# Later placement of the per-tile table evacuation in the ScalarE stream of the setup block

A Trainium2 kernel in raw Bass, reviewed for correctness before it was run.

## The reference

~~~python
import numpy as np
import jax
import jax.numpy as jnp
def _softmax(x, axis=-1):
    return jax.nn.softmax(x, axis=axis)
def _gelu(x):
    return jax.nn.gelu(x, approximate=True)
def _silu(x):
    return jax.nn.silu(x)
def _sigmoid(x):
    return jax.nn.sigmoid(x)
def _layernorm(x, axis=-1, eps=1e-05):
    m = jnp.mean(x, axis=axis, keepdims=True)
    v = jnp.var(x, axis=axis, keepdims=True)
    return (x - m) / jnp.sqrt(v + eps)
def _scatter_add(tgt, idx, src, axis=0):
    return tgt.at[idx].add(src)
def _segment_sum(src, seg, n):
    return jax.ops.segment_sum(src, seg, n)
kernel_name = 'mk_gnn_preln_d1_gnn_r32_4bff94'
def setup_inputs(seed: int=0):
    np.random.seed(seed)
    _w = jnp.asarray
    def _rec_inputs():
        import jax
        import jax.numpy as jnp
        _gk = jax.random.key(seed)
        x = -1.686e-05 + 1 * jax.random.normal(jax.random.fold_in(_gk, 1), (3125, 160), jnp.float32)
        _s = jax.random.randint(jax.random.fold_in(_gk, 2), (25000,), 0, 3125, jnp.int32)
        _d = jax.random.randint(jax.random.fold_in(_gk, 3), (25000,), 0, 3125, jnp.int32)
        _loop = jnp.arange(3125, dtype=jnp.int32)
        src = jnp.concatenate([_s, _d, _loop])
        dst = jnp.concatenate([_d, _s, _loop])
        _o = jnp.argsort(dst, stable=True)
        src = src[_o]
        dst = dst[_o]
        edge_attr_4 = -0.000107899 + 1.00008 * jax.random.normal(jax.random.fold_in(_gk, 11), (53125, 4), jnp.float32)
        edge_attr_8 = jax.random.uniform(jax.random.fold_in(_gk, 12), (53125, 8), jnp.float32, 0.0, 1)
        return (x, src, dst, edge_attr_4, edge_attr_8)
    x, src, dst, edge_attr_4, edge_attr_8 = _rec_inputs()
    def _L0_gnn_setup():
        import jax, jax.numpy as jnp
        import numpy as np
        N = 50000
        E = 25000
        MUL0 = 64
        MUL1 = 32
        NB = 8
        HID = 64
        WNUM = MUL0 + MUL0 + MUL1 + MUL1
        D_IN = MUL0 + 3 * MUL1
        AVG_DEG = E / N
        key = jax.random.key(seed)
        ks = jax.random.split(key, 16)
        p = lambda i, s: jax.random.normal(ks[i], s, jnp.float32)
        return {'node_features': p(0, (N, D_IN)), 'edge_sh': p(1, (E, 4)), 'edge_embed': jax.random.uniform(ks[2], (E, NB), jnp.float32), 'W1_s': p(3, (MUL0, MUL0)), 'W1_v': p(4, (MUL1, MUL1)), 'fc_w1': p(5, (NB, HID)), 'fc_b1': jnp.zeros((HID,), jnp.float32), 'fc_w2': p(6, (HID, WNUM)) * 0.1, 'fc_b2': jnp.zeros((WNUM,), jnp.float32), 'W2_s': p(7, (96, 96)), 'W2_v': p(8, (96, MUL1)), 'Wsc_s': p(9, (MUL0, 96)), 'Wsc_v': p(10, (MUL1, MUL1)), 'edge_index': jax.random.randint(ks[11], (2, E), 0, N)}
    _L0_gnn_all = _L0_gnn_setup()
    _L0_gnn_in = {k: v for k, v in _L0_gnn_all.items() if k in ('W1_s', 'W1_v', 'fc_w1', 'fc_b1', 'fc_w2', 'fc_b2', 'W2_s', 'W2_v', 'Wsc_s', 'Wsc_v')}
    del _L0_gnn_all
    return {'x': x, 'src': src, 'dst': dst, 'edge_attr_4': edge_attr_4, 'edge_attr_8': edge_attr_8, 'L0_gnn_W1_s': _L0_gnn_in['W1_s'], 'L0_gnn_W1_v': _L0_gnn_in['W1_v'], 'L0_gnn_fc_w1': _L0_gnn_in['fc_w1'], 'L0_gnn_fc_b1': _L0_gnn_in['fc_b1'], 'L0_gnn_fc_w2': _L0_gnn_in['fc_w2'], 'L0_gnn_fc_b2': _L0_gnn_in['fc_b2'], 'L0_gnn_W2_s': _L0_gnn_in['W2_s'], 'L0_gnn_W2_v': _L0_gnn_in['W2_v'], 'L0_gnn_Wsc_s': _L0_gnn_in['Wsc_s'], 'L0_gnn_Wsc_v': _L0_gnn_in['Wsc_v']}
def reference(x, src, dst, edge_attr_4, edge_attr_8, L0_gnn_W1_s, L0_gnn_W1_v, L0_gnn_fc_w1, L0_gnn_fc_b1, L0_gnn_fc_w2, L0_gnn_fc_b2, L0_gnn_W2_s, L0_gnn_W2_v, L0_gnn_Wsc_s, L0_gnn_Wsc_v):
    import jax
    import jax.numpy as jnp
    def _L0_gnn_ref(node_features, edge_sh, edge_embed, W1_s, W1_v, fc_w1, fc_b1, fc_w2, fc_b2, W2_s, W2_v, Wsc_s, Wsc_v, edge_index):
        import jax, jax.numpy as jnp
        import numpy as np
        N = 50000
        E = 25000
        MUL0 = 64
        MUL1 = 32
        NB = 8
        HID = 64
        WNUM = MUL0 + MUL0 + MUL1 + MUL1
        D_IN = MUL0 + 3 * MUL1
        AVG_DEG = E / N
        n = node_features.shape[0]
        s = node_features[:, :MUL0]
        v = node_features[:, MUL0:].reshape(n, MUL1, 3)
        xs = s @ W1_s / np.sqrt(MUL0)
        xv = jnp.einsum('nmc,mk->nkc', v, W1_v) / np.sqrt(MUL1)
        src, dst = (edge_index[0], edge_index[1])
        sh0 = edge_sh[:, 0]
        sh1 = edge_sh[:, 1:4]
        w = jax.nn.silu(edge_embed @ fc_w1 + fc_b1) @ fc_w2 + fc_b2
        w_ss = w[:, :MUL0]
        w_sv = w[:, MUL0:2 * MUL0]
        w_vs = w[:, 2 * MUL0:2 * MUL0 + MUL1]
        w_vv = w[:, 2 * MUL0 + MUL1:]
        xs_e = xs[src]
        xv_e = xv[src]
        m0_a = w_ss * xs_e * sh0[:, None]
        m1_a = (w_sv * xs_e)[:, :, None] * sh1[:, None, :]
        m1_b = w_vs[:, :, None] * xv_e * sh0[:, None, None]
        m0_b = w_vv * jnp.einsum('emc,ec->em', xv_e, sh1) / np.sqrt(3.0)
        msg = jnp.concatenate([m0_a, m0_b, m1_a.reshape(-1, MUL0 * 3), m1_b.reshape(-1, MUL1 * 3)], axis=1)
        agg = jax.ops.segment_sum(msg, dst, num_segments=n) / np.sqrt(AVG_DEG)
        agg_s = agg[:, :96]
        agg_v = agg[:, 96:].reshape(n, 96, 3)
        out_s = agg_s @ W2_s / np.sqrt(96.0)
        out_v = jnp.einsum('nmc,mk->nkc', agg_v, W2_v) / np.sqrt(96.0)
        out_s = out_s + s @ Wsc_s / np.sqrt(MUL0)
        out_v = out_v + jnp.einsum('nmc,mk->nkc', v, Wsc_v) / np.sqrt(MUL1)
        scalars = jax.nn.silu(out_s[:, :MUL0])
        gates = jax.nn.silu(out_s[:, MUL0:MUL0 + MUL1])
        gated = out_v * gates[:, :, None]
        feats = jnp.concatenate([scalars, gated.reshape(n, MUL1 * 3)], axis=1)
        return node_features + feats
    edge_index = jnp.stack([src, dst])
    h = jnp.maximum(_layernorm(x, axis=-1), 0.0)
    x = x + _L0_gnn_ref(h, edge_attr_4, edge_attr_8, L0_gnn_W1_s, L0_gnn_W1_v, L0_gnn_fc_w1, L0_gnn_fc_b1, L0_gnn_fc_w2, L0_gnn_fc_b2, L0_gnn_W2_s, L0_gnn_W2_v, L0_gnn_Wsc_s, L0_gnn_Wsc_v, edge_index)
    return x
_drawn_inputs = setup_inputs
def setup_inputs(seed=0):
    import zlib
    import numpy as np
    out = dict(_drawn_inputs(seed))
    spreads = {'L0_gnn_fc_b1': (0.0, 0.1), 'L0_gnn_fc_b2': (0.0, 0.1)}
    factors = {}
    for name, (base, spread) in spreads.items():
        noise = np.random.default_rng([zlib.crc32(name.encode()), seed]).standard_normal(out[name].shape)
        drawn = base * np.exp(spread * noise) if base else spread * noise
        out[name] = jnp.asarray(drawn.astype(out[name].dtype))
    for name, factor in factors.items():
        out[name] = (out[name] * factor).astype(out[name].dtype)
    return out
~~~

## The kernel before

This version deadlocked:

~~~text
DeadlockException: Deadlock detected!
simulate(): machine quiescent with 37 timeline(s) still parked — deadlock:
  core 0 I-162: parked on SemWait { wait: SyncWait { sync_type: semaphore, id: 116, ant_name: Some("s_tabps"), wait_mode: sem_ge_imm, wait_value: Some(1), wait_reg: None }, receive_overhead_ns: 8 }
  core 0 I-163: parked on DeviceAcquire { device: Engine { engine: Activation, component: WAIT_STAGE }, role: OTHER, parts: DeviceParts { mask: 65535, mode: 0 } }
  core 0 I-164: parked on DeviceAcquire { device: Engine { engine: Activation, component: WAIT_STAGE }, role: OTHER, parts: DeviceParts { mask: 65535, mode: 0 } }
  core 0 I-166: parked on DeviceAcquire { device: Engine { engine: Activation, component: WAIT_STAGE }, role: OTHER, parts: DeviceParts { mask: 65535, mode: 0 } }
  core 0 I-167: parked on DeviceAcquire { device: Engine { engine: Activation, component: WAIT_STAGE }, role: OTHER, parts: DeviceParts { mask: 65535, mode: 0 } }
  core 0 I-168: parked on DeviceAcquire { device: Engine { engine: Activation, component: WAIT_STAGE }, role: OTHER, parts: DeviceParts { mask: 65535, mode: 0 } }
  core 0 I-170: parked on DeviceAcquire { device: Engine { engine: Activation, component: WAIT_STAGE }, role: OTHER, parts: DeviceParts { mask: 65535, mode: 0 } }
  core 0 I-171: parked on DeviceAcquire { device: Engine { engine: Activation, component: WAIT_STAGE }, role: OTHER, parts: DeviceParts { mask: 65535, mode: 0 } }
[cut]
~~~

~~~python
from contextlib import ExitStack
import concourse.bass as bass
from concourse import mybir
F32 = mybir.dt.float32
I32 = mybir.dt.int32
ALU = mybir.AluOpType
ACT = mybir.ActivationFunctionType
AX = mybir.AxisListType
N = 3125
E = 53125
D = 160
S0, V0, NC = 64, 32, 3
VD = V0 * NC
NB, HID, WN = 8, 64, 192
TE = 128
QT = 4
NQ = -(-E // (TE * QT))
NT = NQ * QT
EP = NT * TE
SLOTS = 4
NI = NQ // SLOTS
WIN = 16
AC = 5
NTN = 125
NN = N // NTN
EPS = 1e-5
assert NI * SLOTS == NQ and NN * NTN == N
def build(nc, x, src_t, dst_t, dst_q, sh_t, emb_t, w1s, w1v, fc1, fb1, fc2, fb2, w2s, w2v, wscs, wscv, out):
    ctx = ExitStack()
    with ctx:
        def sb(name, shape, dt=F32):
            return ctx.enter_context(nc.sbuf_tensor(name, shape, dt))
        def sem(name):
            return ctx.enter_context(nc.semaphore(name))
        x_sb = sb("x_sb", [NTN, NN, D])
        h_sb = sb("h_sb", [NTN, NN, D])
        hT1 = sb("hT1", [128, NN, NTN])
        hT2 = sb("hT2", [V0, NN, NTN])
        stats = sb("stats", [NTN, NN, 6])
        meanvar = sb("meanvar", [NTN, NN, 2])
        rstd = sb("rstd", [NTN, NN])
        nmr = sb("nmr", [NTN, NN])
        eps = sb("eps", [NTN, 1])
        ident = sb("ident", [128, 128])
        tab = sb("tab", [NTN, 5, D])
        wt1 = sb("wt1", [128, D])
        wt2 = sb("wt2", [V0, V0])
        wsc1 = sb("wsc1", [128, WN])
        wsc2 = sb("wsc2", [V0, V0])
        wbc = sb("wbc", [128, WN])
        wa = sb("wa", [128, 96])
        fc1_sb = sb("fc1_sb", [NB + 1, HID])
        fc2_sb = sb("fc2_sb", [HID + 1, WN])
        src_sb = sb("src_sb", [128, NT], I32)
        dst_sb = sb("dst_sb", [128, NT], I32)
        dstrel = sb("dstrel", [128, NT + QT])
        sh_sb = sb("sh_sb", [128, NT + QT, 4])
        minb = sb("minb", [128, NT])
        iota = sb("iota", [128, WIN, 4])
        dq = sb("dq", [NQ, QT, TE], I32)
        dmin = sb("dmin", [NQ, QT])
        dmax = sb("dmax", [NQ, QT])
        spread = sb("spread", [NQ, QT])
        base = sb("base", [1, NT])
        base_i = sb("base_i", [1, NT], I32)
        spreadrow = sb("spreadrow", [1, NT])
        widest = sb("widest", [1, 1])
        widest_i = sb("widest_i", [1, 1], I32)
        idx = sb("idx", [128, SLOTS, QT], I32)
        gath = sb("gath", [128, SLOTS, QT, D])
        emb = sb("emb", [NB + 1, SLOTS, QT * TE])
        hid = sb("hid", [HID + 1, 2, QT * TE])
        P = sb("P", [128, 2, QT, 2 * D])
        S = sb("S", [128, 2, QT, WIN, 4])
        agg = sb("agg", [128, (N + WIN) * AC])
        act_o = sb("act_o", [NTN, 4, 96])
        res = sb("res", [NTN, 4, D])
        ps = ctx.enter_context(nc.psum_tensor("ps", [128, 8, 512], F32))
        table = nc.dram_tensor("table", [N, D], F32, kind="Internal").ap()
        dmin_d = nc.dram_tensor("dmin_d", [NQ, QT], F32, kind="Internal").ap()
        spread_d = nc.dram_tensor("spread_d", [NQ, QT], F32, kind="Internal").ap()
        agg_v = agg[:, 0:N * AC].rearrange("p (n c) -> p n c", c=AC)
        xv = x.rearrange("(t p) d -> p t d", p=NTN)
        outv = out.rearrange("(t p) d -> t p d", p=NTN)
        def vec(ap):
            return ap.rearrange("p (m c) -> p c m", c=NC)
        s_x, s_emb0, s_idx, s_dq, s_w, s_zero = (sem("s_" + n) for n in ("x", "emb0", "idx", "dq", "w", "zero"))
        s_eps, s_ident, s_iota, s_ones = (sem("s_" + n) for n in ("eps", "ident", "iota", "ones"))
        s_stat, s_std, s_rstd, s_h, s_hT, s_hTsb = (sem("s_" + n) for n in ("stat", "std", "rstd", "h", "hT", "hTsb"))
        s_tabps, s_tabsb, s_scaled, s_dve = (sem("s_" + n) for n in ("tabps", "tabsb", "scaled", "dve"))
        s_tabw = [sem(f"s_tabw{i}") for i in range(5)]
        s_mm, s_mmout, s_mmb, s_mmrow, s_spread = (sem("s_" + n) for n in ("mm", "mmout", "mmb", "mmrow", "spread"))
        WZERO = 4
        wloads = [
            (wt1[0:S0, 0:S0], w1s), (wt1[64:96, 64:96], w1v), (wt1[96:128, 96:128], w1v), (wt2[:, :], w1v),
            (wsc1[0:S0, 0:96], wscs), (wsc1[64:96, 96:128], wscv), (wsc1[96:128, 128:160], wscv), (wsc2[:, :], wscv),
            (wa[0:S0, :], w2s[0:S0, :]), (wa[64:128, 0:V0], w2v[0:S0, :]),
            (wbc[0:32, 96:128], w2v[S0:96, :]), (wbc[32:64, 128:160], w2v[S0:96, :]),
            (wbc[64:96, 160:192], w2v[S0:96, :]), (wbc[96:128, 0:96], w2s[S0:96, :]),
            (fc1_sb[0:NB, :], fc1), (fc1_sb[NB:NB + 1, :], fb1),
            (fc2_sb[0:HID, :], fc2), (fc2_sb[HID:HID + 1, :], fb2),
        ]
        WIDE = [(0, 2), (2, 4)]
        with nc.Block() as block:
            @block.sync
            def _(sp):
                sp.dma_start(x_sb[:, 0:NN, :], xv).then_inc(s_x, 16)
                sp.wait_ge(s_zero, 1)
                for dst, w in wloads:
                    sp.dma_start(dst, w).then_inc(s_w, 16)
                for t in range(NN):
                    sp.wait_ge(s_tabsb, t + 1)
                    sp.dma_start(table[t * NTN:(t + 1) * NTN, :], tab[:, t % 5, :]).then_inc(s_tabw[t % 5], 16)
                for i in range(5):
                    sp.wait_ge(s_tabw[i], 16 * 5)
            @block.gpsimd
            def _(pool):
                nc.gpsimd.memset(ident[:, :], 0.0).then_inc(s_ident, 1)
                pool.wait_ge(s_ident, 1)
                nc.gpsimd.affine_select(out=ident[:, :], in_=ident[:, :], compare_op=ALU.not_equal, fill=1.0, base=0,
                                        pattern=[[-1, 128]], channel_multiplier=1).then_inc(s_ident, 1)
                nc.gpsimd.iota(iota[:, :, :], pattern=[[1, WIN], [0, 4]], base=0, channel_multiplier=0,
                               allow_small_or_imprecise_dtypes=True).then_inc(s_iota, 1)
                nc.gpsimd.memset(hid[:, :, :], 1.0)
                nc.gpsimd.memset(emb[:, :, :], 1.0)
                nc.gpsimd.memset(agg[:, :], 0.0).then_inc(s_ones, 1)
                pool.wait_ge(s_iota, 1)
                pool.wait_ge(s_ones, 1)
            @block.scalar
            def _(act):
                def table_rows(t):
                    act.wait_ge(s_tabps, t + 1)
                    if t >= 5:
                        act.wait_ge(s_tabw[t % 5], 16 * (t // 5))
                    nc.scalar.copy(tab[:, t % 5, :], ps[0:NTN, 4 + t % 2, 0:D]).then_inc(s_tabsb, 1)
                act.dma_start(dq[:, :, :], dst_q).then_inc(s_dq, 16)
                act.dma_start(src_sb[:, :], src_t).then_inc(s_idx, 16)
                act.dma_start(dst_sb[:, :], dst_t).then_inc(s_idx, 16)
                act.dma_start(sh_sb[:, :, :], sh_t).then_inc(s_idx, 16)
                act.wait_ge(s_mm, 1)
                act.dma_start(dmin_d, dmin[:, :]).then_inc(s_mmout, 16)
                act.dma_start(spread_d, spread[:, :]).then_inc(s_mmout, 16)
                act.wait_ge(s_mmout, 32)
                flat = dmin_d.rearrange("q t -> (q t)").unsqueeze(0)
                act.dma_start(minb[:, :], flat.broadcast_to([128, NT])).then_inc(s_mmb, 16)
                act.dma_start(base[:, :], flat).then_inc(s_mmb, 16)
                act.dma_start(spreadrow[:, :], spread_d.rearrange("q t -> (q t)").unsqueeze(0)).then_inc(s_mmb, 16)
                act.wait_ge(s_eps, 1)
                for t in range(NN):
                    if t % 5 == 0:
                        act.wait_ge(s_stat, t // 5 + 1)
                        nc.scalar.activation(rstd[:, t:t + 5], meanvar[:, t:t + 5, 1], ACT.Sqrt,
                                             bias=eps[:, 0:1]).then_inc(s_std, 1)
                        act.wait_ge(s_rstd, t // 5 + 1)
                    r, m = rstd[:, t:t + 1], nmr[:, t:t + 1]
                    nc.scalar.activation(h_sb[:, t, 0:S0], x_sb[:, t, 0:S0], ACT.Relu, bias=m, scale=r)
                    nc.scalar.activation(h_sb[:, t, S0:D].rearrange("p (c m) -> p c m", c=NC), vec(x_sb[:, t, S0:D]),
                                         ACT.Relu, bias=m, scale=r).then_inc(s_h, 1)
                    if t >= 1:
                        table_rows(t - 1)
                table_rows(NN - 1)
            @block.vector
            def _(dve):
                def h_columns(t):
                    dve.wait_ge(s_hT, t + 1)
                    nc.vector.tensor_copy(hT1[:, t, :], ps[:, t % 2, 0:NTN])
                    nc.vector.tensor_copy(hT2[:, t, :], ps[0:V0, 2 + t % 2, 0:NTN]).then_inc(s_hTsb, 1)
                chain = [0]
                def link(ins):
                    chain[0] += 1
                    ins.then_inc(s_dve, 1)
                    dve.wait_ge(s_dve, chain[0])
                nc.vector.memset(wt1[:, :], 0.0)
                nc.vector.memset(wsc1[:, :], 0.0)
                nc.vector.memset(wbc[:, :], 0.0)
                nc.vector.memset(eps[:, :], EPS).then_inc(s_eps, 1)
                link(nc.vector.memset(wa[:, :], 0.0))
                nc.vector.memset(dstrel[:, NT:], 0.0).then_inc(s_zero, 1)
                dve.wait_ge(s_dq, 16)
                nc.vector.tensor_reduce(dmin[:, :], dq[:, :, :], AX.X, ALU.min)
                link(nc.vector.tensor_reduce(dmax[:, :], dq[:, :, :], AX.X, ALU.max))
                nc.vector.tensor_tensor(spread[:, :], dmax[:, :], dmin[:, :], ALU.subtract).then_inc(s_mm, 1)
                dve.wait_ge(s_x, 16)
                for g in range(NN // 5):
                    sl = slice(5 * g, 5 * g + 5)
                    for t in range(5 * g, 5 * g + 5):
                        ins = nc.vector.bn_stats(stats[:, t, :], x_sb[:, t, :])
                    link(ins)
                    for t in range(5 * g, 5 * g + 5):
                        ins = nc.vector.bn_aggr(meanvar[:, t, :], stats[:, t, :])
                    ins.then_inc(s_stat, 1)
                    dve.wait_ge(s_std, g + 1)
                    link(nc.vector.reciprocal(rstd[:, sl], rstd[:, sl]))
                    nc.vector.scalar_tensor_tensor(nmr[:, sl], meanvar[:, sl, 0], -1.0, rstd[:, sl],
                                                   ALU.mult, ALU.mult).then_inc(s_rstd, 1)
                    if g == 0:
                        dve.wait_ge(s_w, 16 * len(wloads))
                        a, b = S0 ** -0.5, V0 ** -0.5
                        c = (2.0 / 96.0) ** 0.5
                        for ap, k in ((wt1[0:64, :], a), (wt1[64:128, :], b), (wt2[:, :], b), (wsc1[0:64, :], a),
                                      (wsc1[64:128, :], b), (wsc2[:, :], b), (wa[:, :], c), (wbc[0:96, :], c),
                                      (wbc[96:128, :], c * 3.0 ** -0.5)):
                            ins = nc.vector.tensor_scalar_mul(ap, ap, k)
                        ins.then_inc(s_scaled, 1)
                    if g >= 1:
                        for t in range(5 * g - 5, 5 * g):
                            h_columns(t)
                for t in range(NN - 5, NN):
                    h_columns(t)
                dve.wait_ge(s_idx, 48)
                dve.wait_ge(s_mmb, 48)
                link(nc.vector.scalar_tensor_tensor(dstrel[:, 0:NT], dst_sb[:, :], float(WIN), minb[:, :],
                                                    ALU.add, ALU.subtract))
                nc.vector.tensor_scalar_add(base[:, :], base[:, :], -float(WIN))
                link(nc.vector.tensor_reduce(widest[:, :], spreadrow[:, :], AX.X, ALU.max))
                nc.vector.tensor_scalar_add(widest_i[:, :], widest[:, :], 1.0).then_inc(s_spread, 1)
                dve.wait_ge(s_spread, 1)
            @block.tensor
            def _(pe):
                pe.wait_ge(s_ident, 2)
                for t in range(NN + 1):
                    if t < NN:
                        pe.wait_ge(s_h, t + 1)
                        if t >= 2:
                            pe.wait_ge(s_hTsb, t - 1)
                        nc.tensor.transpose(ps[:, t % 2, 0:NTN], h_sb[:, t, 0:128], ident[0:NTN, 0:NTN])
                        nc.tensor.transpose(ps[0:V0, 2 + t % 2, 0:NTN], h_sb[:, t, 128:D],
                                            ident[0:NTN, 0:NTN]).then_inc(s_hT, 1)
                    if t >= 1:
                        u = t - 1
                        if u == 0:
                            pe.wait_ge(s_scaled, 1)
                        pe.wait_ge(s_hTsb, u + 1)
                        if u >= 2:
                            pe.wait_ge(s_tabsb, u - 1)
                        nc.tensor.matmul(ps[0:NTN, 4 + u % 2, 0:128], hT1[:, u, :], wt1[:, 0:128],
                                         start=True, stop=True)
                        nc.tensor.matmul(ps[0:NTN, 4 + u % 2, 128:D], hT2[:, u, :], wt2[:, :],
                                         start=True, stop=True).then_inc(s_tabps, 1)
        p_emb = [sem(f"p_emb{u}") for u in range(SLOTS)]
        p_gath = [sem(f"p_gath{u}") for u in range(SLOTS)]
        p_idx, p_hidps, p_hid, p_w, p_prod, p_S, p_out, p_agg, p_win = (
            sem("p_" + n) for n in ("idx", "hidps", "hid", "w", "prod", "S", "out", "agg", "win"))
        pass_sems = p_emb + p_gath + [p_idx, p_hidps, p_hid, p_w, p_prod, p_S, p_out, p_agg, p_win]
        def hid_ps(u):
            return ps[0:HID, u % 2, :]
        def w_ps(u):
            return ps[:, 2 + 2 * (u % 2):4 + 2 * (u % 2), :].rearrange("p b (j w) -> p (b j) w", j=2)
        def out_ps(u):
            return ps[:, 6 + u % 2, 0:QT * WIN * AC].rearrange("p (j n c) -> p j n c", j=QT, c=AC)
        end = nc.values_load(widest_i[0:1, 0:1], min_val=1, max_val=N,
                             skip_runtime_bounds_check_because="dst lies in [0, N)")
        def passes():
            with nc.Block() as block:
                @block.sync
                def _(sp):
                    def step(i, u):
                        q = i * SLOTS + u
                        if not (isinstance(i, int) and i == 0):
                            sp.wait_ge(p_hidps, q - SLOTS + 1)
                        sp.dma_start(emb[0:NB, u, :],
                                     emb_t[:, bass.ds(q * (QT * TE), QT * TE)]).then_inc(p_emb[u], 16)
                    for u in range(SLOTS):
                        step(0, u)
                    with sp.Fori(1, NI) as i:
                        for u in range(SLOTS):
                            step(i, u)
                @block.gpsimd
                def _(pool):
                    def step(i, u):
                        q = i * SLOTS + u
                        if not (isinstance(i, int) and i == 0):
                            pool.wait_ge(p_prod, q - SLOTS + 1)
                        nc.gpsimd.tensor_copy(idx[:, u, :], src_sb[:, bass.ds(q * QT, QT)]).then_inc(p_idx, 1)
                        pool.wait_ge(p_idx, q + 1)
                        nc.gpsimd.nop(nofuse=True)
                        for j in range(QT):
                            nc.gpsimd.indirect_dma_start(
                                gath[:, u, j, :], None, table,
                                bass.IndirectOffsetOnAxis(ap=idx[:, u, j:j + 1], axis=0)).then_inc(p_gath[u], 16)
                    for u in range(SLOTS):
                        step(0, u)
                    with pool.Fori(1, NI) as i:
                        for u in range(SLOTS):
                            step(i, u)
                @block.scalar
                def _(act):
                    def step(i, u):
                        q = i * SLOTS + u
                        act.wait_ge(p_hidps, q + 1)
                        if not (isinstance(i, int) and q < 2):
                            act.wait_ge(p_w, q - 1)
                        nc.scalar.activation(hid[0:HID, u % 2, :], hid_ps(u), ACT.Silu).then_inc(p_hid, 1)
                    for u in range(SLOTS):
                        step(0, u)
                    with act.Fori(1, NI) as i:
                        for u in range(SLOTS):
                            step(i, u)
                @block.vector
                def _(dve):
                    nc.vector.tensor_scalar_add(dstrel[:, 0:NT], dstrel[:, 0:NT], -float(WIN))
                    nc.vector.tensor_scalar(base[:, :], base[:, :], float(WIN), float(N - 1),
                                            ALU.add, ALU.min).then_inc(p_win, 1)
                    dve.wait_ge(p_win, 1)
                    nc.vector.tensor_scalar_mul(base_i[:, :], base[:, :], float(AC)).then_inc(p_win, 1)
                    dve.wait_ge(p_win, 2)
                    def selector(q, u, j):
                        t = q * QT + j
                        return nc.vector.scalar_tensor_tensor(
                            S[:, u % 2, j, :, :], iota[:, :, :], dstrel[:, bass.ds(t, 1)],
                            sh_sb[:, bass.ds(t, 1), :].broadcast_to([128, WIN, 4]), ALU.is_equal, ALU.mult)
                    def products(i, q, u):
                        dve.wait_ge(p_gath[u], (i + 1) * (16 * QT))
                        dve.wait_ge(p_w, q + 1)
                        w, g = w_ps(u), gath[:, u, :, :]
                        xs = g[:, :, 0:S0].unsqueeze(2).broadcast_to([128, QT, 2, S0])
                        xvec = g[:, :, S0:D].rearrange("p j (c m) -> p j c m", c=NC)
                        pu = P[:, u % 2, :, :]
                        nc.vector.tensor_tensor(pu[:, :, 0:128].rearrange("p j (a m) -> p j a m", a=2),
                                                w[:, :, 0:128].rearrange("p j (a m) -> p j a m", a=2), xs, ALU.mult)
                        for a in range(2):
                            lo = 128 + VD * a
                            wv = w[:, :, 128 + V0 * a:128 + V0 * (a + 1)].unsqueeze(2).broadcast_to([128, QT, NC, V0])
                            ins = nc.vector.tensor_tensor(
                                pu[:, :, lo:lo + VD].rearrange("p j (c m) -> p j c m", c=NC), wv, xvec, ALU.mult)
                        ins.then_inc(p_prod, 1)
                    def add_windows(q, u, more=True):
                        _, cols = nc.values_load_multi_w_load_instructions(
                            base_i[0:1, bass.ds(q * QT, QT)], engines=[mybir.EngineType.DVE], min_val=0,
                            max_val=(N - 1) * AC, skip_runtime_bounds_check_because="base is clamped to [0, N)")
                        for j in range(QT):
                            dve.wait_ge(p_out, q * QT + (j + 1))
                            if more:
                                selector(q + 2, u, j).then_inc(p_S, 1)
                            if not (isinstance(q, int) and q == 0 and j == 0):
                                dve.wait_ge(p_agg, q * QT + j)
                            a = agg[:, bass.ds(cols[j], WIN * AC)]
                            nc.vector.tensor_tensor(a, ps[:, 6 + u % 2, j * WIN * AC:(j + 1) * WIN * AC], a,
                                                    ALU.add).then_inc(p_agg, 1)
                    def step(i, u):
                        q = i * SLOTS + u
                        if isinstance(i, int) and u < 2:
                            for j in range(QT):
                                selector(q, u, j).then_inc(p_S, 1)
                        else:
                            add_windows(q - 2, u)
                        products(i, q, u)
                    for u in range(SLOTS):
                        step(0, u)
                    with dve.Fori(1, NI) as i:
                        for u in range(SLOTS):
                            step(i, u)
                    add_windows(NQ - 2, 0, more=False)
                    add_windows(NQ - 1, 1, more=False)
                    dve.wait_ge(p_agg, NT)
                @block.tensor
                def _(pe):
                    def hidden(i, q, u):
                        pe.wait_ge(p_emb[u], (i + 1) * 16)
                        if not (isinstance(q, int) and q < 2):
                            pe.wait_ge(p_hid, q - 1)
                        nc.tensor.matmul(hid_ps(u), fc1_sb[:, :], emb[:, u, :], start=True,
                                         stop=True).then_inc(p_hidps, 1)
                    def weights(q, u):
                        pe.wait_ge(p_hid, q + 1)
                        if not (isinstance(q, int) and q < 2):
                            pe.wait_ge(p_prod, q - 1)
                        for j in range(QT):
                            ins = nc.tensor.matmul(w_ps(u)[:, j, 0:WN], hid[:, u % 2, j * TE:(j + 1) * TE],
                                                   fc2_sb[:, :], start=True, stop=True)
                        ins.then_inc(p_w, 1)
                    def scatter(q, u):
                        pe.wait_ge(p_prod, q + 1)
                        pe.wait_ge(p_S, q * QT + QT)
                        if not (isinstance(q, int) and q < 2):
                            pe.wait_ge(p_agg, q * QT - QT)
                        for j in range(QT):
                            pj, sj, oj = P[:, u % 2, j, :], S[:, u % 2, j, :, :], out_ps(u)[:, j, :, :]
                            nc.tensor.matmul(oj[:, :, 0:4], pj[:, 0:128], sj, start=True, stop=True)
                            nc.tensor.matmul(oj[0:VD, :, 4], pj[:, 128:128 + VD], sj[:, :, 0], start=True, stop=True)
                            for c in range(NC):
                                lo = 128 + VD + V0 * c
                                ins = nc.tensor.matmul(oj[VD:128, :, 4], pj[:, lo:lo + V0], sj[:, :, 1 + c],
                                                       start=(c == 0), stop=(c == NC - 1), tile_position=(0, VD))
                            ins.then_inc(p_out, 1)
                    def step(i, u):
                        q = i * SLOTS + u
                        first = isinstance(i, int) and i == 0
                        hidden(i, q, u)
                        if not (first and u < 1):
                            weights(q - 1, u - 1)
                        if not (first and u < 2):
                            scatter(q - 2, u)
                    for u in range(SLOTS):
                        step(0, u)
                    with pe.Fori(1, NI) as i:
                        for u in range(SLOTS):
                            step(i, u)
                    weights(NQ - 1, SLOTS - 1)
                    scatter(NQ - 2, 0)
                    scatter(NQ - 1, 1)
            nums = [s.num for s in pass_sems]
            assert max(nums) - min(nums) + 1 == len(nums)
            nc.gpsimd.sem_clear(range(min(nums), max(nums) + 1))
            nc.all_engine_barrier()
        with nc.Fori(0, end, WIN):
            passes()
        e_ps, e_act, e_sum, e_xh, e_gate = (sem("e_" + n) for n in ("ps", "act", "sum", "xh", "gate"))
        e_out = [sem(f"e_out{i}") for i in range(4)]
        def o_ps(t):
            return ps[0:NTN, t % 4, 0:WN]
        with nc.Block() as block:
            @block.tensor
            def _(pe):
                for t in range(NN):
                    if t >= 4:
                        pe.wait_ge(e_gate, t - 3)
                    a = agg_v[:, t * NTN:(t + 1) * NTN, :]
                    o = o_ps(t)
                    nc.tensor.matmul(o, hT1[:, t, :], wsc1[:, :], start=True, stop=False)
                    nc.tensor.matmul(o[:, 160:192], hT2[:, t, :], wsc2[:, :], start=False, stop=False)
                    nc.tensor.matmul(o, a[:, :, 4], wbc[:, :], start=False, stop=False)
                    nc.tensor.matmul(o[:, 0:96], a[0:S0, :, 0], wa[0:S0, :], start=False, stop=False)
                    for c in range(NC):
                        ins = nc.tensor.matmul(o[:, 96 + V0 * c:96 + V0 * (c + 1)], a[S0:128, :, 1 + c],
                                               wa[S0:128, 0:V0], start=False, stop=(c == NC - 1))
                    ins.then_inc(e_ps, 1)
            @block.scalar
            def _(act):
                for t in range(NN):
                    act.wait_ge(e_ps, t + 1)
                    if t >= 4:
                        act.wait_ge(e_sum, t - 3)
                    nc.scalar.activation(act_o[:, t % 4, :], o_ps(t)[:, 0:96], ACT.Silu).then_inc(e_act, 1)
            @block.gpsimd
            def _(pool):
                for g in range(NN // 5):
                    sl = slice(5 * g, 5 * g + 5)
                    nc.gpsimd.tensor_tensor(x_sb[:, sl, 0:S0], x_sb[:, sl, 0:S0], h_sb[:, sl, 0:S0], ALU.add)
                    xo = x_sb[:, sl, S0:D].rearrange("p t (m c) -> p t m c", c=NC)
                    ho = h_sb[:, sl, S0:D].rearrange("p t (c m) -> p t m c", c=NC)
                    nc.gpsimd.tensor_tensor(xo, xo, ho, ALU.add).then_inc(e_xh, 1)
            @block.vector
            def _(dve):
                for t in range(NN):
                    r = res[:, t % 4, :]
                    dve.wait_ge(e_act, t + 1)
                    if t >= 4:
                        dve.wait_ge(e_out[t % 4], 16 * (t // 4))
                    g = act_o[:, t % 4, S0:96].unsqueeze(1).broadcast_to([NTN, NC, V0])
                    v = o_ps(t)[:, 96:192].rearrange("p (c m) -> p c m", c=NC)
                    nc.vector.tensor_tensor(vec(r[:, S0:D]), v, g, ALU.mult).then_inc(e_gate, 1)
                    dve.wait_ge(e_xh, t // 5 + 1)
                    nc.vector.tensor_tensor(r[:, 0:S0], act_o[:, t % 4, 0:S0], x_sb[:, t, 0:S0], ALU.add)
                    dve.wait_ge(e_gate, t + 1)
                    nc.vector.tensor_tensor(r[:, S0:D], r[:, S0:D], x_sb[:, t, S0:D], ALU.add).then_inc(e_sum, 1)
            @block.sync
            def _(sp):
                for t in range(NN):
                    sp.wait_ge(e_sum, t + 1)
                    sp.dma_start(outv[t], res[:, t % 4, :]).then_inc(e_out[t % 4], 16)
                for i in range(4):
                    sp.wait_ge(e_out[i], 16 * len(range(i, NN, 4)))
def kernel(**inputs):
    import numpy as np
    import concourse.bacc as bacc
    from concourse.bass_utils import run_bass_kernel_spmd as run
    a = {k: np.asarray(v) for k, v in inputs.items()}
    pad = EP - E
    src = np.pad(a["src"], (0, pad), mode="edge")
    dst = np.pad(a["dst"], (0, pad), mode="edge")
    sh = np.pad(a["edge_attr_4"], ((0, pad + QT * TE), (0, 0)))
    emb = np.pad(a["edge_attr_8"], ((0, pad), (0, 0)))
    p = "L0_gnn_"
    arrays = {
        "x": a["x"],
        "src_t": src.reshape(NT, TE).T,
        "dst_t": dst.reshape(NT, TE).T,
        "dst_q": dst.reshape(NQ, QT, TE),
        "sh_t": sh.reshape(NT + QT, TE, 4).transpose(1, 0, 2),
        "emb_t": emb.T,
        "w1s": a[p + "W1_s"], "w1v": a[p + "W1_v"],
        "fc1": a[p + "fc_w1"], "fb1": a[p + "fc_b1"][None, :],
        "fc2": a[p + "fc_w2"], "fb2": a[p + "fc_b2"][None, :],
        "w2s": a[p + "W2_s"], "w2v": a[p + "W2_v"],
        "wscs": a[p + "Wsc_s"], "wscv": a[p + "Wsc_v"],
    }
    arrays = {k: np.ascontiguousarray(v) for k, v in arrays.items()}
    nc = bacc.Bacc("TRN2", target_bir_lowering=False, num_devices=1)
    aps = [nc.dram_tensor(k, v.shape, mybir.dt.from_np(v.dtype), kind="ExternalInput").ap() for k, v in arrays.items()]
    o = nc.dram_tensor("out", (N, D), F32, kind="ExternalOutput").ap()
    build(nc, *aps, o)
    r = run(nc, [arrays], core_ids=[0])
    return r.results[0]["out"]
~~~

## The change

The setup block normalises 25 node tiles, transposes them, multiplies them by the first-layer weights and stores the rows in a DRAM table for the edge passes. VectorE copies the transposes out of PSUM one group of five tiles late, so ScalarE now evacuates table rows five tiles behind its own activations instead of one. The last five row blocks are evacuated after the loop. The overlap of normalisation, transposes and table building is meant to stay while the circular wait goes away.

~~~diff
--- before.py
+++ after.py
@@ -155,11 +155,12 @@
                     r, m = rstd[:, t:t + 1], nmr[:, t:t + 1]
                     nc.scalar.activation(h_sb[:, t, 0:S0], x_sb[:, t, 0:S0], ACT.Relu, bias=m, scale=r)
                     nc.scalar.activation(h_sb[:, t, S0:D].rearrange("p (c m) -> p c m", c=NC), vec(x_sb[:, t, S0:D]),
                                          ACT.Relu, bias=m, scale=r).then_inc(s_h, 1)
-                    if t >= 1:
-                        table_rows(t - 1)
-                table_rows(NN - 1)
+                    if t >= 5:
+                        table_rows(t - 5)
+                for t in range(NN - 5, NN):
+                    table_rows(t)
             @block.vector
             def _(dve):
                 def h_columns(t):
                     dve.wait_ge(s_hT, t + 1)
~~~

## The check

The check is the build for the chip, then a run in the instruction-level simulator with its race detector on. The run must end, and the outputs must be finite and agree with the reference within bounds. The ways it can end:

A. it passes
B. a data race: two accesses to the same memory (SBUF, PSUM or DRAM) that nothing orders, a PSUM bank conflict among them
C. a semaphore race: a wait that different increments can meet, or an increment or clear that is not ordered with a wait and can change what the wait sees
D. deadlock or hang: instructions wait on each other for ever, whether the build finds the cycle, the simulator stops, or the run times out
E. NaN or inf turns up in an output or on the way
F. wrong values: finite, but they differ from the reference by more than the check allows
G. a read of memory that was never written or still holds another tile's data, or an access out of bounds
H. the build refuses the kernel: no space, an operand or instruction that the hardware rules do not allow, or a check of the builder such as low-precision accumulation
I. the chip stops the program with an error

## The review, before the run

**The old cycle.** ScalarE waited for `s_tabps >= 1` at t=1. That needs `h_columns(0)`, which VectorE runs only in g=1 after `dve.wait_ge(s_std, g + 1)`. The second `s_std` comes from ScalarE at t=5, so neither could move.

**The new order, by trip.**
- At t=5 ScalarE posts `s_std`=2, waits for `s_rstd`=2, writes h(5) and enters `table_rows(0)`.
- VectorE then runs `h_columns(0..4)`. PE u=0 needs `s_scaled` and `s_hTsb >= 1`, and both are reachable.
- PE u=2 needs `s_tabsb >= 1`, which t=5 gives. u=3 needs 2 from t=6, and u=4 needs 3 from t=7.
- `h_columns(4)` needs `s_hT >= 5`. The transposes of t=4 follow u=2, so this is met.
- At t=9 `table_rows(4)` needs `s_tabps >= 5`. PE u=4 needs `s_h >= 6` and `s_hTsb >= 5`, and both are there.
- In general, trips 5g to 5g+4 evacuate rows 5g-5 to 5g-1, exactly the batch VectorE copies in iteration g.
- The tail `range(NN - 5, NN)` matches VectorE's last batch, 20 to 24. Each of the 25 rows is evacuated once, in order.

**Setup buffers.**
- `tab` has five slots, guarded by `s_tabw[t % 5] >= 16 * (t // 5)`. The final SP waits of 80 match five writes per slot.
- PSUM banks 4 and 5 are reused after `s_tabsb >= u - 1`; banks 0 to 3 after `s_hTsb >= t - 1`.
- The `s_w` (288), `s_idx` (48), `s_mmout` (32) and `s_mmb` (48) waits all ask for the full total.

**Edge passes.**
- `emb` reuse waits for `p_hidps >= q - 3`; `idx` and `gath` reuse waits for `p_prod >= q - 3`. Each `p_gath[u]` wait is for all 64 increments of the trip.
- `hid` is held by `p_w >= q - 1`. `w_ps` is held by `p_prod >= q - 1`.
- `P` and `S` are rewritten only after `p_out` covers the scatter two quads earlier. Output banks are reused after `p_agg >= q * QT - QT`.
- `p_S`, `p_out` and `p_agg` all end at 416. The last increments are consumed before the clear, and a barrier follows it.
- No wait cycle appears: `scatter(q-2)` needs products and selectors finished by VectorE step q-2 (or the initial ones).

**Least trusted place.** `scatter` increments `p_out` per j, and VectorE reads `ps[:, 6 + u % 2, j * WIN * AC:...]` after `q * QT + (j + 1)`. PE may already be writing j+1 in the same bank. The columns are disjoint (80 per j), so no byte is shared. The Trainium skill's PSUM page says such same-bank, same-quadrant access collides on the chip even at different addresses. A detector working by bank would report it; one working by bytes would not. Every other bank is handed over whole.

**PSUM accumulation.** The three-matmul group on partitions 96 to 127 has no other start between its members. A start for the next j clears bits, not finished data. In the epilogue one start covers all 192 columns and later matmuls add. Only the last has stop, which the Trainium skill's PSUM page says has no observable hardware effect.

**Indices and space.**
- SBUF use is about 184 KiB per partition, below 208.
- A base clamped at 3124 gives column 15620, plus 80 is 15700, within 15705.
- A tile of 128 sorted edges spans far fewer than 16 nodes at mean degree 17, so one window pass should suffice.
- Pad edges carry zero `sh`, so their messages vanish.

**Layouts and numerics.** The c-major vector layout agrees across `h_sb`, `wt1`/`wt2`, the table, `P` and `wbc`. The factor sqrt(2/96), with 3^-0.5 on the dot-product rows, matches the reference. All arithmetic is fp32.

**Uninitialised data.** `agg`, the bias rows of `emb` and `hid`, and the zero blocks of `wt1`, `wsc1`, `wbc` and `wa` are all set before use. Each `out_ps` block is fully written.

**Build.** The previous version reached simulation, and this edit adds no new instruction form.

Chances: A 0.63, B 0.22, C 0.02, D 0.04, E 0.01, F 0.04, G 0.02, H 0.01, I 0.01.

Forecast: A.

## The result

The version failed with a data race.

~~~text
PsumBankConflict: PSUM bank conflict (core 0): DVE READ(ps) and the earlier PE WRITE(ps) both use PSUM bank 6, partitions 0-31, and nothing orders them: the earlier instruction is PE instruction #123 and engine DVE is only synchronized with PE instructions through #116. Two engines may not access one 2048-byte PSUM bank within the same 32-partition quadrant at the same time, reads included and whether or not their bytes overlap (here partitions 0-95 on PE and 0-127 on DVE): the bank is one single-ported RAM per partition and the hardware does not arbitrate. On trn2 the NEFF runs to completion and NRT reports TRAINIUM_NC_ERROR_TYPE_PSUM_COLLISION (NRT_EXEC_COMPLETED_WITH_ERR, code 1004), a colliding read can return corrupted data and a colliding Activation or DVE write is mostly dropped; measured for every pairing of a PE write, an Activation read or write and a DVE read or write in one block, clean across quadrants and across banks. Order the two with a semaphore wait, or put them on different banks. (neuron-cc's scheduler fences such pairs, in a pass concourse does not run; Tile serializes the accesses to each PSUM bank.)
Prior Instruction I-1609 :  PE Matmult out=[dt.float32@ps_set+3236:[[4096, 96], [5, 16]]] in=[dt.float32@S_set+128:[[512, 128], [4, 16]], dt.float32@P_set+768:[[2560, 128], [1, 96]]] start_tensor_calc=True stop_tensor_calc=True tile_size=(128, 128) tile_position=(0, 0) 
Current Instruction I-1017 : DVE TensorTensor out=[dt.float32@agg_set:R[DVE_tmp_1020][[15705, 128], [1, 80]]] in=[dt.float32@ps_set+3072:[[4096, 128], [1, 80]], dt.float32@agg_set:R[DVE_tmp_1020][[15705, 128], [1, 80]]] op=AluOpType.add  update:S[p_agg]++1
~~~

## The repair

A later version passed the same check. Against the failing version:

~~~diff
--- before.py
+++ after.py
@@ -48,7 +48,7 @@
         wsc1 = sb("wsc1", [128, WN])
         wsc2 = sb("wsc2", [V0, V0])
         wbc = sb("wbc", [128, WN])
-        wa = sb("wa", [128, 96])
+        wa = sb("wa", [128, 96 + V0])
         fc1_sb = sb("fc1_sb", [NB + 1, HID])
         fc2_sb = sb("fc2_sb", [HID + 1, WN])
         src_sb = sb("src_sb", [128, NT], I32)
@@ -94,7 +94,7 @@
         wloads = [
             (wt1[0:S0, 0:S0], w1s), (wt1[64:96, 64:96], w1v), (wt1[96:128, 96:128], w1v), (wt2[:, :], w1v),
             (wsc1[0:S0, 0:96], wscs), (wsc1[64:96, 96:128], wscv), (wsc1[96:128, 128:160], wscv), (wsc2[:, :], wscv),
-            (wa[0:S0, :], w2s[0:S0, :]), (wa[64:128, 0:V0], w2v[0:S0, :]),
+            (wa[0:S0, 0:96], w2s[0:S0, :]), (wa[64:128, 96:96 + V0], w2v[0:S0, :]),
             (wbc[0:32, 96:128], w2v[S0:96, :]), (wbc[32:64, 128:160], w2v[S0:96, :]),
             (wbc[64:96, 160:192], w2v[S0:96, :]), (wbc[96:128, 0:96], w2s[S0:96, :]),
             (fc1_sb[0:NB, :], fc1), (fc1_sb[NB:NB + 1, :], fb1),
@@ -329,8 +329,8 @@
                         _, cols = nc.values_load_multi_w_load_instructions(
                             base_i[0:1, bass.ds(q * QT, QT)], engines=[mybir.EngineType.DVE], min_val=0,
                             max_val=(N - 1) * AC, skip_runtime_bounds_check_because="base is clamped to [0, N)")
+                        dve.wait_ge(p_out, q + 1)
                         for j in range(QT):
-                            dve.wait_ge(p_out, q * QT + (j + 1))
                             if more:
                                 selector(q + 2, u, j).then_inc(p_S, 1)
                             if not (isinstance(q, int) and q == 0 and j == 0):
@@ -383,7 +383,7 @@
                                 lo = 128 + VD + V0 * c
                                 ins = nc.tensor.matmul(oj[VD:128, :, 4], pj[:, lo:lo + V0], sj[:, :, 1 + c],
                                                        start=(c == 0), stop=(c == NC - 1), tile_position=(0, VD))
-                            ins.then_inc(p_out, 1)
+                        ins.then_inc(p_out, 1)
                     def step(i, u):
                         q = i * SLOTS + u
                         first = isinstance(i, int) and i == 0
@@ -421,10 +421,10 @@
                     nc.tensor.matmul(o, hT1[:, t, :], wsc1[:, :], start=True, stop=False)
                     nc.tensor.matmul(o[:, 160:192], hT2[:, t, :], wsc2[:, :], start=False, stop=False)
                     nc.tensor.matmul(o, a[:, :, 4], wbc[:, :], start=False, stop=False)
-                    nc.tensor.matmul(o[:, 0:96], a[0:S0, :, 0], wa[0:S0, :], start=False, stop=False)
+                    nc.tensor.matmul(o[:, 0:96], a[:, :, 0], wa[:, 0:96], start=False, stop=False)
                     for c in range(NC):
-                        ins = nc.tensor.matmul(o[:, 96 + V0 * c:96 + V0 * (c + 1)], a[S0:128, :, 1 + c],
-                                               wa[S0:128, 0:V0], start=False, stop=(c == NC - 1))
+                        ins = nc.tensor.matmul(o[:, 96 + V0 * c:96 + V0 * (c + 1)], a[:, :, 1 + c],
+                                               wa[:, 96:96 + V0], start=False, stop=(c == NC - 1))
                     ins.then_inc(e_ps, 1)
             @block.scalar
             def _(act):
~~~

## Which parts matter

Each of these was run through the same check:

- only the part of the repair at lines 51 to 51 (from `wa = sb("wa", [128, 96])`) of the failing version: was refused by the build ("AssertionError: in_.size() = 6144, out.size() = 8192 in_.shape = (64, 96), out.shape = (64, 128) /   line 493, in kernel: build(nc, *aps, o) /   line 105, in build: @block.sync")
- only the part of the repair at lines 97 to 97 (from `(wa[0:S0, :], w2s[0:S0, :]), (wa[64:128, 0:V0], w2v[0:S0, :]),`) of the failing version: was refused by the build ("IndexError: slice (Some(96), Some(128), None) for dimension 1 is out of range [0, 96] for [128, 96] /   line 493, in kernel: build(nc, *aps, o) /   line 97, in build: (wa[0:S0, 0:96], w2s[0:S0, :]), (wa[64:128, 96:96 + V0], w2v[0:S0, :]),")
- only the part of the repair at lines 332 to 333 (from `for j in range(QT):`) of the failing version: read memory that it had not written, or went out of bounds ("RuntimeError: Attempt to read data for psum tensor ps (id: 1) accessed memory that's partially uninitialized")
- only the part of the repair at lines 386 to 386 (from `ins.then_inc(p_out, 1)`) of the failing version: deadlocked ("DeadlockException: Deadlock detected! / simulate(): machine quiescent with 6 timeline(s) still parked — deadlock: /   core 0 I-1031: parked on SemWait { wait: SyncWait { sync_type: semaphore, id: 144, ant_name: Some("p_out"), wait_mode: sem_ge_imm, wait_value: Some(3), wait_reg: None }, receive_overhead_ns: 7 }")
- only the part of the repair at lines 424 to 427 (from `nc.tensor.matmul(o[:, 0:96], a[0:S0, :, 0], wa[0:S0, :], start=False, `) of the failing version: was refused by the build ("IndexError: slice (Some(96), Some(128), None) for dimension 1 is out of range [0, 96] for [128, 96] /   line 493, in kernel: build(nc, *aps, o) /   line 414, in build: @block.tensor")
- the repair without its part at lines 51 to 51 (from `wa = sb("wa", [128, 96])`) of the failing version: was refused by the build ("IndexError: slice (Some(96), Some(128), None) for dimension 1 is out of range [0, 96] for [128, 96] /   line 493, in kernel: build(nc, *aps, o) /   line 97, in build: (wa[0:S0, 0:96], w2s[0:S0, :]), (wa[64:128, 96:96 + V0], w2v[0:S0, :]),")

## Why

**The lines.** In `scatter`, each pass of `for j in range(QT)` issues five matmuls into `out_ps(u)` and ends with `ins.then_inc(p_out, 1)`. All four j blocks lie in one bank, `ps[:, 6 + u % 2, 0:QT * WIN * AC]`. In `add_windows`, VectorE waits `dve.wait_ge(p_out, q * QT + (j + 1))` and then reads that bank. That wait orders VectorE behind the quad's blocks 0 to j and no later one. Nothing holds PE back from blocks j+1 to 3 of the same quad, because `scatter` waits on `p_agg` only before its own j loop, and not at all for `q < 2`.

**The message, decoded.**
- VectorE reads `ps_set+3072`, which is 6 × 512: bank 6, columns 0 to 79, so j=0.
- PE writes `ps_set+3236`, which is 3072 + 164, and 164 = 2 × 80 + 4. This is j=2, component 4. `S_set+128` (2 × 64) and `P_set+768` (2 × 320 + 128) agree, so it is `oj[0:VD, :, 4]`.

**The trip.** Count PE matmuls and transposes from 1.
- The setup block has 25 × 4 = 100.
- Step u=0 adds `hidden` (101). Step u=1 adds `hidden` and four weight matmuls (102 to 106).
- Step u=2 adds `hidden` and `weights(1)` (107 to 111), then `scatter(0)`. Block j=0 is 112 to 116, j=1 is 117 to 121, and the second matmul of j=2 is 123.

VectorE at step(0, 2) waits for `p_out >= 1`, which #116 supplies. This gives the tool's "only synchronized with PE instructions through #116". #123 follows and is unordered with the read. The columns differ, but the rule is per bank and quadrant.

**What the diff had to do with it.** The moved `table_rows` calls cured the setup deadlock and let the run reach the edge passes. The racing lines were already in the earlier version.

**What cures it.** Two lines go together: one `p_out` increment per quad, after the last matmul, and one `dve.wait_ge(p_out, q + 1)` before VectorE's j loop. VectorE then reads the bank only after all twenty matmuls of the quad. In the other direction, `scatter(q + 2)` still waits for `p_agg >= q * QT + QT`, all four adds. The bank changes hands whole, so this is a cure and not a silencing of the check.

Neither line works alone.
- With only the wait changed, increments still come per j, so `q + 1` = 1 is met after block 0 of quad 0. VectorE may then read blocks not yet written, and that run reported partially uninitialised PSUM.
- With only the increment changed, `scatter(0)` and `scatter(1)` raise `p_out` to 2. In code order VectorE stands in `add_windows(0, 2)` at j=2, waiting for 3, before its `products` for q=2. PE stands later at `scatter(2)`, waiting for `p_prod >= 3`. Each waits for the other, and the printed wait value is 3.

**The other parts.** The wider `wa`, its load lines and the epilogue matmuls depend on each other: any one alone is refused by the build. They touch neither bank 6 in the passes nor `p_out`. They replace matmuls on rows 0–63 and rows 64–127 into one bank by full-height matmuls padded with zeros, so the values stay the same. The Trainium skill's PSUM page says writes from different row tiles into one bank and quadrant also collide. This may therefore remove a second fault that the first stop hid.

**Not settled.** The two `p_out` lines were not run without the `wa` parts, so whether the check would also have refused the old epilogue is open. The part of the repair that cures the reported conflict is the two `p_out` lines; whether they alone pass the whole check is not run.

## On a chip

It would do harm on a chip whenever the read and the write overlap in time: the Trainium skill's PSUM page records that a TensorE write and a VectorE read in one bank and quadrant, disjoint columns included, end the run with status 1004, and colliding reads mostly return wrong data. Wrong partial sums could then be added into `agg`. Whether the two accesses do overlap on a chip in this kernel is not run.

## The review in hindsight

The review named the cause and chose another letter. Its "Least trusted place" gave the right pair of lines, the right bank, the disjoint 80-column blocks and the rule that such access collides. It then stopped at "A detector working by bank would report it; one working by bytes would not", and left B at 0.22.

The open question was already closed under The check: answer B reads "a PSUM bank conflict among them", so bank conflicts are part of what is checked, and the review itself had stated that disjoint columns collide. What remained was to ask whether any wait orders VectorE's read of block j against PE's writes of blocks j+1 to 3. `scatter` has no wait inside its j loop, and for q=0 it has no `p_agg` wait at all. Counting PE instructions through `scatter(0)` would have shown VectorE released at #116 with fifteen more writes to that bank still to come.

The setup trace was right: the circular wait was gone and the run reached the edge passes. The epilogue paragraph covered the start flags but not the row ranges of the matmuls that share a bank.

## What to carry to other kernels

Treat a PSUM bank as one object per 32-partition quadrant: a semaphore that hands over some columns while the other engine still writes others in the same bank and quadrant does not prevent the collision. Check that the signal follows the last matmul into the bank, or that each separately signalled block has its own bank, and that PE waits for the last read before it writes the bank again. When the granularity of an increment changes, change every wait on it too; here each half alone failed, one with an uninitialised read and one with a deadlock. After a deadlock is cured, review the code behind it as if it were new, since the deadlocked run had not reached it.
